# A change to a kernel

A Trainium2 kernel in raw Bass for eight cores. Each change is traced through the code before it is run; then its result is given, and at the end why.

## The inputs

From the reference program:

~~~python
kernel_name = 'mk_conv_seq_d2_conv_nchw512_66f062'
~~~

The reference program's inputs, by name, type and shape, before any split over the cores:

~~~text
x: float32 [8, 512, 32, 32]
L0_conv_gn_w: float32 [512]
L0_conv_gn_b: float32 [512]
L0_conv_qkv_w: float32 [1536, 512]
L0_conv_qkv_b: float32 [1536]
L0_conv_proj_w: float32 [512, 512]
L0_conv_proj_b: float32 [512]
L1_conv_w_qkv: float32 [512, 1536]
L1_conv_b_qkv: float32 [1536]
L1_conv_w_proj: float32 [512, 512]
L1_conv_b_proj: float32 [512]
~~~

## The kernel

This version passes the check below.

~~~python
from contextlib import ExitStack
import concourse.bass as bass
from concourse import mybir
F32 = mybir.dt.float32
F32R = mybir.dt.float32r
ALU = mybir.AluOpType
ACT = mybir.ActivationFunctionType
AX_X = mybir.AxisListType.X
P = 128
LAYERS = 2
HEADS = 8
PAIRS = HEADS // 2
BANK = 512
GROUPS = 32
EPS = 1e-6
HI, LO = 0, 1
QUAD = 32
K_ORDER = (0, 2, 1, 3)
STEPS = 8 * PAIRS
SLOTS = 3
QUARTERS = 4 * PAIRS
BY_PE = 1
SHUFFLED = QUARTERS - BY_PE
def schedule(layer):
    items = [[] for _ in range(STEPS)]
    for p in range(PAIRS):
        for quarter in range(4):
            step = 8 * p + 2 * quarter + 5
            for part in range(2):
                if step + 2 + part < STEPS - 1:
                    items[step + 2 + part].append(("proj", p, quarter, part))
    for step, item in ((0, ("v", 0, 1)), (1, ("v", 0, 2)), (1, ("v", 0, 3)), (2, ("k", 1, 0)),
                       (3, ("k", 1, 1)), (3, ("q", 1, 0)), (4, ("q", 1, 1)), (5, ("v", 1, 0)), (6, ("v", 1, 1)), (8, ("v", 1, 2)),
                       (10, ("k", 2, 0)), (12, ("k", 2, 1)), (14, ("q", 2, 0)), (16, ("v", 1, 3)), (18, ("q", 2, 1)),
                       (20, ("k", 3, 0)), (22, ("k", 3, 1)), (22, ("q", 3, 0)), (24, ("q", 3, 1))):
        items[step].append(item)
    for p in range(PAIRS):
        for quarter in range(4):
            step = 8 * p + 2 * quarter + 5
            if step < STEPS - 1:
                items[step].append(("pv", p, quarter))
    return items
FIRST_K, FIRST_Q, SECOND_K = ("k", 0, 0), ("q", 0, 0), ("k", 0, 1)
BETWEEN = [("q", 0, 1), ("v", 0, 0)]
END_A = [("pv", 3, 1), ("turn", 60), ("proj", 3, 0, 0), ("turn", 61), ("proj", 3, 0, 1), ("turn", 62), ("turn", 63),
         ("proj", 3, 1, 0), ("proj", 3, 1, 1)]
END_B = [("pv", 3, 3), ("pv", 3, 2)]
END_C = [("proj", 3, 3, 0), ("proj", 3, 3, 1), ("proj", 3, 2, 0), ("proj", 3, 2, 1)]
WEIGHTS = [("k", 1, 0), ("q", 1, 1), ("v", 2, 3), ("v", 3, 4), ("o", 0, 5), ("k", 2, 6), ("q", 2, 8), ("o", 1, 11),
           ("k", 3, 13), ("o", 2, 18), ("q", 3, 19), ("v", 4, 20), ("v", 5, 21), ("k", 4, 24), ("q", 4, 25), ("o", 3, 27)]
def group_banks():
    order = [(0, ("norm", "mean")), (0, ("norm", "var")), (0, FIRST_K), (0, FIRST_Q), (0, SECOND_K)]
    for layer in range(LAYERS):
        order += [(layer, key) for key in BETWEEN]
        order += [(layer, key) for step in schedule(layer) for key in step]
        order += [(layer, key) for key in END_A + END_B + END_C]
        if layer + 1 < LAYERS:
            order += [(layer + 1, FIRST_K), (layer + 1, FIRST_Q), (layer + 1, SECOND_K)]
    return {key: n % 2 for n, key in enumerate(found for found in order if found[1][0] != "turn")}
def build(nc, x, w, b, gn, pb, y):
    C, T = x.shape
    KC = C // P
    D = C // HEADS
    SCALE = float(D) ** -0.5
    HALF = T // 2
    NC8 = T // P
    NB = T // QUAD
    assert D == 64 and KC == 4 and PAIRS == 4 and HALF == BANK and NC8 == 8
    with ExitStack() as ctx:
        def sb(name, shape, dt=F32):
            return ctx.enter_context(nc.sbuf_tensor(name, shape, dt))
        def sem(name):
            return ctx.enter_context(nc.semaphore(name))
        xs = sb("xs", [P, 2, KC, T], F32R)
        acc = sb("acc", [P, KC, T])
        wt = {n: sb(f"w_{n}", [P, 2, KC, P], F32R) for n in "qk"}
        wv = sb("w_v", [P, 2, KC, 2 * P], F32R)
        wo = [sb(f"w_o{i}", [P, 2, KC, P], F32R) for i in range(2)]
        stage = [sb(f"w_stage{i}", [P, KC, P]) for i in range(2)]
        qs = sb("q_heads", [P, 2, T])
        ks = sb("k_heads", [P, 2, T])
        vst = sb("v_pixels", [P, PAIRS, NC8, P])
        probs = [sb(f"probs{i}", [P, T]) for i in range(3)]
        blocks = [sb(f"probs_blocks{i}", [P, NB, 2, 2, QUAD]) for i in range(2)]
        pt = [sb(f"probs_t{i}", [P, NC8, 4, 2, 2 * QUAD]) for i in range(2)]
        o_sum = sb("o_sum", [P, 2, 256])
        o_hi = sb("o_hi", [P, 2, 256], F32R)
        ident = sb("ident", [P, P])
        o_lo = sb("o_lo", [P, 2, 256], F32R)
        averager = sb("averager", [P, P])
        bias = sb("bias", [P, LAYERS * PAIRS, 3])
        gnw = sb("gnw", [P, KC])
        gnb = sb("gnb", [P, KC])
        oscale = sb("oscale", [P, LAYERS])
        obias = sb("obias", [P, LAYERS, KC])
        stats = sb("stats", [P, KC, 2, 6])
        moments = sb("moments", [P, KC, 2])
        gmean = sb("gmean", [P, KC])
        cvar = sb("cvar", [P, KC])
        rstd = sb("rstd", [P, KC])
        power = sb("power", [P, KC])
        coef_a = sb("coef_a", [P, KC])
        coef_b = sb("coef_b", [P, KC])
        neg_max = sb("neg_max", [P, 2])
        row_sum = sb("row_sum", [P, 2])
        row_inv = sb("row_inv", [P, 8])
        ps_s = [ctx.enter_context(nc.psum_tensor(f"ps_scores{i}", [P, T], F32)) for i in range(SLOTS)]
        ps_m = [ctx.enter_context(nc.psum_tensor(f"ps_small{i}", [P, BANK], F32)) for i in range(2)]
        scores_ready = sem("scores_ready")
        max_ready = sem("max_ready")
        exp_done = sem("exp_done")
        inv_ready = sem("inv_ready")
        probs_ready = sem("probs_ready")
        blocks_ready = sem("blocks_ready")
        landed = [sem(f"landed{i}") for i in range(2)]
        pt_used = sem("pt_used")
        turned_out = [sem(f"turned_out_{name}") for name in ("act", "dve")]
        small_free = [sem(f"small_free{i}") for i in range(2)]
        to_act = sem("to_act")
        to_dve = sem("to_dve")
        o_out = sem("o_out")
        o_split = sem("o_split")
        act_own = sem("act_own")
        w_first = [sem(f"w_first{n}") for n in range(4)]
        stage_ready = [sem(f"stage_ready{i}") for i in range(2)]
        stage_used = [sem(f"stage_used{i}") for i in range(2)]
        w_hi = sem("w_hi")
        w_ready = {n: sem(f"w_ready_{n}") for n in "qkvo"}
        acc_ready = [sem(f"acc_ready{c}") for c in range(KC)]
        acc_done = sem("acc_done")
        out_ready = sem("out_ready")
        stored = sem("stored")
        dve_own = sem("dve_own")
        moments_ready = sem("moments_ready")
        var_ready = sem("var_ready")
        rstd_ready = sem("rstd_ready")
        coef_ready = sem("coef_ready")
        x_ready = [sem(f"x_ready{n}") for n in range(2)]
        x_hi = sem("x_hi")
        x_split = [[sem(f"x_split{half}_{n}") for n in range(2)] for half in range(2)]
        params = sem("params")
        const_ready = sem("const_ready")
        pool_own = sem("pool_own")
        bank = group_banks()
        steps = [schedule(layer) for layer in range(LAYERS)]
        KINDS = "qkvo"
        halves = [slice(0, HALF), slice(HALF, T)]
        OUTPUT = [halves[0], slice(3 * 256, T), slice(HALF, 3 * 256)]
        FIRST_W = [("k", 0), ("q", 0), ("v", 0), ("v", 1)]
        raw = blocks[0][:].rearrange("p j h b i -> p (j h b i)").rearrange("p (c t) -> p c t", c=KC)
        def hi_count(layer, half, c):
            return (2 * layer + half) * KC + c + 1
        def late(c):
            return c // (KC // 2)
        def first_w(n):
            return pt[0][:].rearrange("p c a h i -> p (c a h i)")[:, n * BANK:(n + 1) * BANK].rearrange("p (k m) -> p k m", k=KC)
        def w_tile(kind, pair, part):
            if kind == "v":
                return wv[:, part, :, pair % 2 * P:(pair % 2 + 1) * P]
            return wo[pair % 2][:, part] if kind == "o" else wt[kind][:, part]
        def passes(layer):
            used = [found for found in WEIGHTS if found[1] < PAIRS or layer + 1 < LAYERS]
            return [(len(WEIGHTS) * layer + n, *found) for n, found in enumerate(used)]
        every_pass = [(n, kind, layer * PAIRS + pair) for layer in range(LAYERS) for n, kind, pair, _ in passes(layer)]
        def load_stage(queue, n):
            found = [(kind, g) for m, kind, g in every_pass if m == n]
            for kind, g in found:
                queue.dma_start(stage[n % 2][:].rearrange("p k m -> p (k m)"), w[g, :, KINDS.index(kind), :]).then_inc(stage_ready[n % 2], 16)
        def landings(g):
            return 16 * 16 * len([n for n in range(g + 1) if n % QUARTERS < SHUFFLED and n % 2 == g % 2])
        def probs_of(u):
            return ks[:, 0, :] if u == 2 * STEPS - 1 else probs[u % 3][:]
        def turned_slot(layer, u):
            return ps_s[(2 * layer * STEPS + u + 1) % SLOTS]
        def turned_from(layer, u, half):
            return turned_slot(layer, u)[:, halves[half]].rearrange("p (c a i) -> p c a i", c=4, a=4)
        def turned_place(u, half):
            b, h = u // 2 % 2, u % 2
            return pt[u // 4 % 2][:, 4 * half:4 * half + 4, :, h, b * QUAD:(b + 1) * QUAD]
        def quarter_cols(quarter):
            return slice(quarter * 256, (quarter + 1) * 256)
        block = ctx.enter_context(nc.Block())
        @block.sync
        def _(sp):
            for c in range(KC):
                for half in range(2):
                    sp.dma_start(acc[:, c, halves[half]], x[c * P:(c + 1) * P, halves[half]]).then_inc(acc_ready[c], 16)
            for n, (kind, pair) in enumerate(FIRST_W):
                sp.dma_start(first_w(n).rearrange("p k m -> p (k m)"), w[pair, :, KINDS.index(kind), :]).then_inc(w_first[n], 16)
            sp.dma_start(bias[:], b.rearrange("t p j -> p t j")).then_inc(params, 16)
            sp.dma_start(gnw[:], gn[0]).then_inc(params, 16)
            sp.dma_start(gnb[:], gn[1]).then_inc(params, 16)
            sp.dma_start(obias[:], pb.rearrange("l p c -> p l c")).then_inc(params, 16)
            for n in range(2):
                load_stage(sp, n)
            def shuffle(g):
                sp.wait_ge(blocks_ready, 1).then_inc(blocks_ready, -1)
                if g > 1:
                    sp.wait_ge(pt_used, max(g - 1, g // QUARTERS * QUARTERS))
                for a in range(4):
                    for to in range(4):
                        sp.dma_start(pt[g % 2][to * QUAD:(to + 1) * QUAD, :, a, :, :].rearrange("p c h i -> p c (h i)"),
                                     blocks[g % 2][a * QUAD:(a + 1) * QUAD, to:NB:4, :, :, :].rearrange("p j h b i -> p j (h b i)")).then_inc(landed[g % 2], 16)
            for layer in range(LAYERS):
                for n in range(SHUFFLED):
                    shuffle(layer * QUARTERS + n)
            for pixels in OUTPUT:
                for c in range(KC):
                    sp.wait_ge(out_ready, 1).then_inc(out_ready, -1)
                    sp.dma_start(y[c * P:(c + 1) * P, pixels], acc[:, c, pixels]).then_inc(stored, 16)
            sp.wait_ge(stored, len(OUTPUT) * KC * 16)
        @block.tensor
        def _(pe):
            holder = {}
            def start_small(layer, key):
                n = bank[layer, key]
                pe.wait_ge(small_free[n], 1).then_inc(small_free[n], -1)
                holder[n] = (layer, key)
                return ps_m[n]
            def emptied(layer, key):
                if holder[bank[layer, key]] == (layer, key):
                    pe.wait_ge(small_free[bank[layer, key]], 1)
            def project_qk(layer, key):
                kind, pair, half = key
                fresh = kind == "k" and pair == 0
                if half == 0:
                    pe.wait_ge(w_ready[kind], 1).then_inc(w_ready[kind], -1)
                out = start_small(layer, key)
                if fresh:
                    terms = [(wl, HI, k) for k in range(KC) for wl in (HI, LO)] + [(HI, LO, k) for k in K_ORDER]
                else:
                    terms = [(wl, xl, k) for k in K_ORDER for wl, xl in ((HI, HI), (HI, LO), (LO, HI))]
                for n, (wl, xl, k) in enumerate(terms):
                    if fresh and xl == LO:
                        pe.wait_ge(x_split[half][late(k)], 1).then_inc(x_split[half][late(k)], -1)
                    elif fresh and wl == HI:
                        pe.wait_ge(x_hi, hi_count(layer, half, k))
                    last = nc.tensor.matmul(out[:], wt[kind][:, wl, k, :], xs[:, xl, k, halves[half]], start=n == 0, stop=n == len(terms) - 1)
                last.then_inc(to_act, 1)
            def project_v(layer, key):
                _, two, n = key
                if n == 0:
                    pe.wait_ge(w_ready["v"], 2).then_inc(w_ready["v"], -2)
                out = start_small(layer, key)
                terms = [(wl, xl, k) for k in K_ORDER for wl, xl in ((HI, HI), (LO, HI), (HI, LO))]
                for i in range(2):
                    pixels = slice((2 * n + i) * P, (2 * n + i + 1) * P)
                    for m, (wl, xl, k) in enumerate(terms):
                        last = nc.tensor.matmul(out[:, i * 256:(i + 1) * 256], xs[:, xl, k, pixels], wv[:, wl, k, :], start=m == 0, stop=m == len(terms) - 1)
                last.then_inc(to_act, 1)
            def scores(layer, step):
                p, qb = divmod(step, NC8)
                if qb == 0:
                    for key in (("k", p, 0), ("k", p, 1), ("q", p, 0)):
                        emptied(layer, key)
                if qb == NC8 // 2:
                    emptied(layer, ("q", p, 1))
                first = 2 * (layer * STEPS + step)
                if first + 1 >= SLOTS:
                    pe.wait_ge(exp_done, first + 2 - SLOTS)
                for half in range(2):
                    for h in range(2):
                        rows = slice(h * D, (h + 1) * D)
                        last = nc.tensor.matmul(ps_s[(first + h) % SLOTS][:, halves[half]], qs[rows, p % 2, qb * P:(qb + 1) * P], ks[rows, p % 2, halves[half]],
                                                start=True, stop=True)
                        if half == 1:
                            last.then_inc(scores_ready, 1)
            def turn_unit(layer, u):
                n = 2 * layer * STEPS + u
                pe.wait_ge(probs_ready, n + 1)
                if u % 4 < 3:
                    pe.wait_ge(exp_done, n + 2)
                else:
                    for done in turned_out:
                        pe.wait_ge(done, 4 * layer + 1)
                for half in range(2):
                    for c in range(4 * half, 4 * half + 4):
                        last = nc.tensor.transpose(turned_slot(layer, u)[:, c * P:(c + 1) * P], probs_of(u)[:, c * P:(c + 1) * P], ident[:])
                    last.then_inc(to_dve if half else to_act, 1)
            def attend(layer, key):
                _, p, quarter = key
                n = 4 * p + quarter
                if n < SHUFFLED:
                    pe.wait_ge(landed[quarter % 2], landings(QUARTERS * layer + n))
                else:
                    for done in turned_out:
                        pe.wait_ge(done, 4 * (layer + 1))
                out = start_small(layer, key)
                for c in range(NC8):
                    for h in range(2):
                        last = nc.tensor.matmul(out[h * D:(h + 1) * D, 0:256], vst[:, p, c, h * D:(h + 1) * D], pt[quarter % 2][:, c, :, h, :].rearrange("p a (b i) -> p b a i", b=2),
                                                start=c == 0, stop=c == NC8 - 1)
                last.then_inc(to_act, 1)
            def project_out(layer, key):
                _, p, quarter, part = key
                if quarter == 0 and part == 0:
                    pe.wait_ge(w_ready["o"], 1).then_inc(w_ready["o"], -1)
                if part == 0:
                    pe.wait_ge(o_split, 1).then_inc(o_split, -1)
                out = start_small(layer, key)
                for i in range(2):
                    for n, (wl, o) in enumerate(((HI, o_hi), (HI, o_lo), (LO, o_hi))):
                        last = nc.tensor.matmul(out[:, i * 256:(i + 1) * 256], wo[p % 2][:, wl, 2 * part + i, :], o[:, quarter % 2, :], start=n == 0, stop=n == 2)
                last.then_inc(to_dve, 1)
            def group_mean(key):
                pe.wait_ge(moments_ready, 1).then_inc(moments_ready, -1)
                out = start_small(0, key)
                nc.tensor.matmul(out[:, 0:2 * KC], averager[:], moments[:].rearrange("p c s -> p (c s)"), start=True, stop=True).then_inc(to_dve, 1)
            def group_var(key):
                pe.wait_ge(moments_ready, 1).then_inc(moments_ready, -1)
                out = start_small(0, key)
                nc.tensor.matmul(out[:, 0:KC], averager[:], cvar[:], start=True, stop=True).then_inc(to_dve, 1)
            def run(layer, key):
                if key[0] in "qk":
                    project_qk(layer, key)
                elif key[0] == "v":
                    project_v(layer, key)
                elif key[0] == "turn":
                    turn_unit(layer, key[1])
                elif key[0] == "pv":
                    attend(layer, key)
                else:
                    project_out(layer, key)
            pe.wait_ge(const_ready, 1)
            group_mean(("norm", "mean"))
            group_var(("norm", "var"))
            for key in (FIRST_K, FIRST_Q, SECOND_K):
                run(0, key)
            for layer in range(LAYERS):
                scores(layer, 0)
                for key in BETWEEN:
                    run(layer, key)
                for step in range(STEPS):
                    if step + 1 < STEPS:
                        scores(layer, step + 1)
                    for key in steps[layer][step]:
                        run(layer, key)
                for key in END_A + END_B + END_C:
                    run(layer, key)
                if layer + 1 < LAYERS:
                    for key in (FIRST_K, FIRST_Q, SECOND_K):
                        run(layer + 1, key)
        @block.scalar
        def _(act):
            def bias_at(layer, pair, j):
                return bias[:, layer * PAIRS + pair, j:j + 1]
            def own(instruction):
                instruction.then_inc(act_own, 1)
                act.wait_ge(act_own, 1).then_inc(act_own, -1)
            def exps(layer, u):
                n = 2 * layer * STEPS + u
                act.wait_ge(max_ready, 1).then_inc(max_ready, -1)
                nc.scalar.activation(probs_of(u), ps_s[n % SLOTS][:], ACT.Exp, bias=neg_max[:, u % 2:u % 2 + 1],
                                     accum_out=row_sum[:, u % 2:u % 2 + 1]).then_inc(exp_done, 1)
            def keep_qk(layer, key):
                kind, pair, half = key
                n = bank[layer, key]
                act.wait_ge(to_act, 1).then_inc(to_act, -1)
                nc.scalar.activation((qs if kind == "q" else ks)[:, pair % 2, halves[half]], ps_m[n][:], ACT.Identity, bias=bias_at(layer, pair, "qk".index(kind)),
                                     scale=SCALE if kind == "q" else 1.0).then_inc(small_free[n], 1)
            def keep_v(layer, key):
                _, two, i = key
                n = bank[layer, key]
                act.wait_ge(to_act, 1).then_inc(to_act, -1)
                nc.scalar.activation(vst[:, 2 * two:2 * two + 2, 2 * i:2 * i + 2, :].rearrange("p r c m -> p c r m"),
                                     ps_m[n][:].rearrange("p (c r m) -> p c r m", c=2, r=2), ACT.Copy).then_inc(small_free[n], 1)
            def keep_o(layer, key):
                _, p, quarter = key
                n = bank[layer, key]
                act.wait_ge(to_act, 1).then_inc(to_act, -1)
                act.sem_inc(pt_used, 1)
                nc.scalar.activation(o_hi[:, quarter % 2, :], ps_m[n][:, 0:256], ACT.Identity, bias=bias_at(layer, p, 2))
                own(nc.scalar.activation(o_sum[:, quarter % 2, :], ps_m[n][:, 0:256], ACT.Identity, bias=bias_at(layer, p, 2)))
                act.sem_inc(small_free[n], 1)
                act.sem_inc(o_out, 1)
            def keep_turned(layer, u):
                act.wait_ge(to_act, 1).then_inc(to_act, -1)
                nc.scalar.activation(turned_place(u, 0), turned_from(layer, u, 0), ACT.Copy).then_inc(turned_out[0], 1)
            def take(layer, key):
                if key[0] in "qk":
                    keep_qk(layer, key)
                elif key[0] == "v":
                    keep_v(layer, key)
                elif key[0] == "pv":
                    keep_o(layer, key)
                elif key[0] == "turn":
                    keep_turned(layer, key[1])
            def finish(layer, pixels, c):
                act.wait_ge(acc_done, 1).then_inc(acc_done, -1)
                nc.scalar.activation(acc[:, c, pixels], acc[:, c, pixels], ACT.Identity, bias=obias[:, layer, c:c + 1],
                                     scale=oscale[:, layer:layer + 1]).then_inc(out_ready if layer + 1 == LAYERS else x_ready[late(c)], 1)
            def normalise(half, c):
                nc.scalar.activation(raw[:, c, halves[half]], acc[:, c, halves[half]], ACT.Identity, bias=coef_b[:, c:c + 1], scale=coef_a[:, c:c + 1]).then_inc(x_ready[late(c)], 1)
            def round_w(kind, pair, source):
                nc.scalar.activation(w_tile(kind, pair, HI), source, ACT.Copy).then_inc(w_hi, 1)
            def next_stage(n):
                act.wait_ge(stage_used[n % 2], 1).then_inc(stage_used[n % 2], -1)
                load_stage(act, n + 2)
            for n, (kind, pair) in enumerate(FIRST_W):
                act.wait_ge(w_first[n], 16)
                round_w(kind, pair, first_w(n))
            act.wait_ge(coef_ready, 1)
            for half in range(2):
                for c in range(KC):
                    normalise(half, c)
            for key in (FIRST_K, FIRST_Q, SECOND_K):
                take(0, key)
            for layer in range(LAYERS):
                before = BETWEEN
                for step in range(STEPS):
                    inputs = [key for key in before if key[0] in "qkv"]
                    exps(layer, 2 * step)
                    for key in inputs[:1]:
                        take(layer, key)
                    exps(layer, 2 * step + 1)
                    for key in inputs[1:] + [key for key in before if key[0] == "pv"]:
                        take(layer, key)
                    for n, kind, pair, at in passes(layer):
                        if at + 1 == step:
                            next_stage(n)
                    for n, kind, pair, at in passes(layer):
                        if at == step:
                            act.wait_ge(stage_ready[n % 2], 16).then_inc(stage_ready[n % 2], -16)
                            round_w(kind, pair, stage[n % 2][:])
                    before = steps[layer][step]
                for key in before + END_A:
                    take(layer, key)
                for c in range(KC):
                    finish(layer, halves[0], c)
                for key in END_B:
                    take(layer, key)
                for pixels in (halves[1:] if layer + 1 < LAYERS else OUTPUT[1:]):
                    for c in range(KC):
                        finish(layer, pixels, c)
                if layer + 1 < LAYERS:
                    for key in (FIRST_K, FIRST_Q, SECOND_K):
                        take(layer + 1, key)
        @block.vector
        def _(dve):
            def own(instruction):
                instruction.then_inc(dve_own, 1)
                dve.wait_ge(dve_own, 1).then_inc(dve_own, -1)
            def maxima(layer, u):
                dve.wait_ge(scores_ready, 1).then_inc(scores_ready, -1)
                nc.vector.tensor_reduce(neg_max[:, u % 2:u % 2 + 1], ps_s[(2 * layer * STEPS + u) % SLOTS][:], AX_X, ALU.max, negate=True).then_inc(max_ready, 1)
            def inverse(layer, u):
                dve.wait_ge(exp_done, 2 * layer * STEPS + u + 1)
                nc.vector.reciprocal(row_inv[:, u % 8:u % 8 + 1], row_sum[:, u % 2:u % 2 + 1]).then_inc(inv_ready, 1)
            def turn(layer, u):
                if u >= 4 * SHUFFLED:
                    return
                g = layer * QUARTERS + u // 4
                if u % 4 == 0 and g > 1:
                    dve.wait_ge(landed[g % 2], landings(g - 2))
                dve.wait_ge(probs_ready, 2 * layer * STEPS + u + 1)
                done = nc.vector.transpose(blocks[g % 2][:, :, u % 2, u // 2 % 2, :], probs_of(u).rearrange("p (j i) -> p j i", i=QUAD))
                if u % 4 == 3:
                    done.then_inc(blocks_ready, 1)
            def add_projection(layer, key):
                _, p, quarter, part = key
                n = bank[layer, key]
                dve.wait_ge(to_dve, 1).then_inc(to_dve, -1)
                at = acc[:, 2 * part:2 * part + 2, quarter_cols(quarter)]
                add = nc.vector.tensor_tensor(at, ps_m[n][:].rearrange("p (c q) -> p c q", c=2), at, ALU.add)
                if p == PAIRS - 1 and quarter in ((1, 2, 3) if layer + 1 == LAYERS else (1, 2)):
                    own(add)
                    dve.sem_inc(small_free[n], 1)
                    dve.sem_inc(acc_done, 2)
                else:
                    add.then_inc(small_free[n], 1)
            def keep_turned(layer, u):
                dve.wait_ge(to_dve, 1).then_inc(to_dve, -1)
                nc.vector.tensor_copy(turned_place(u, 1), turned_from(layer, u, 1)).then_inc(turned_out[1], 1)
            def take(layer, key):
                if key[0] == "proj":
                    add_projection(layer, key)
                elif key[0] == "turn":
                    keep_turned(layer, key[1])
            def channel_stats(n):
                c, half = n // 2, n % 2
                nc.vector.bn_stats(stats[:, c, half, :], acc[:, c, half * HALF:(half + 1) * HALF]).then_inc(dve_own, 1)
            def channel_moments():
                dve.wait_ge(dve_own, 2 * KC).then_inc(dve_own, -2 * KC)
                for c in range(KC):
                    last = nc.vector.bn_aggr(moments[:, c, :], stats[:, c])
                last.then_inc(moments_ready, 1)
            def last_step():
                dve.wait_ge(dve_own, 1).then_inc(dve_own, -1)
            def group_mean():
                dve.wait_ge(to_dve, 1).then_inc(to_dve, -1)
                n = bank[0, ("norm", "mean")]
                own(nc.vector.tensor_copy(gmean[:], ps_m[n][:, 0:2 * KC].rearrange("p (c s) -> p c s", s=2)[:, :, 0]))
                dve.sem_inc(small_free[n], 1)
            def deviation():
                nc.vector.tensor_tensor(cvar[:], moments[:, :, 0], gmean[:], ALU.subtract).then_inc(dve_own, 1)
            def deviation_squared():
                last_step()
                nc.vector.tensor_tensor(cvar[:], cvar[:], cvar[:], ALU.mult).then_inc(dve_own, 1)
            def channel_variance():
                last_step()
                nc.vector.tensor_tensor(cvar[:], cvar[:], moments[:, :, 1], ALU.add).then_inc(moments_ready, 1)
            def group_variance():
                dve.wait_ge(to_dve, 1).then_inc(to_dve, -1)
                n = bank[0, ("norm", "var")]
                own(nc.vector.tensor_scalar(rstd[:], ps_m[n][:, 0:KC], EPS, None, ALU.add))
                dve.sem_inc(small_free[n], 1)
                dve.sem_inc(var_ready, 1)
            def coefficients():
                dve.wait_ge(rstd_ready, 1)
                nc.vector.tensor_tensor(coef_a[:], rstd[:], gnw[:], ALU.mult).then_inc(dve_own, 1)
                last_step()
                nc.vector.tensor_tensor(coef_b[:], gmean[:], coef_a[:], ALU.mult).then_inc(dve_own, 1)
                last_step()
                nc.vector.tensor_tensor(coef_b[:], gnb[:], coef_b[:], ALU.subtract).then_inc(coef_ready, 1)
            def split_first(half, c):
                nc.vector.tensor_scalar(xs[:, HI, c, halves[half]], acc[:, c, halves[half]], coef_a[:, c:c + 1], coef_b[:, c:c + 1],
                                        ALU.mult, ALU.add).then_inc(x_hi, 1)
            def split_hi(half, c):
                dve.wait_ge(x_ready[late(c)], 1).then_inc(x_ready[late(c)], -1)
                nc.vector.tensor_copy(xs[:, HI, c, halves[half]], acc[:, c, halves[half]]).then_inc(x_hi, 1)
            def rest_x(layer, half, c, source):
                dve.wait_ge(x_hi, hi_count(layer, half, c))
                nc.vector.tensor_tensor(xs[:, LO, c, halves[half]], source[:, c, halves[half]], xs[:, HI, c, halves[half]].bitcast(F32), ALU.subtract).then_inc(x_split[half][1], 1)
            nc.vector.memset(oscale[:, 0:1], 2.0 ** -0.5)
            own(nc.vector.memset(oscale[:, 1:2], 1.0))
            for n in range(2):
                dve.sem_inc(small_free[n], 1)
            for c in range(KC):
                dve.wait_ge(acc_ready[c], 32)
                channel_stats(2 * c)
                channel_stats(2 * c + 1)
            channel_moments()
            group_mean()
            deviation()
            deviation_squared()
            channel_variance()
            group_variance()
            dve.wait_ge(params, 64)
            coefficients()
            own(nc.vector.tensor_scalar(bias[:, :, 0], bias[:, :, 0], SCALE, None, ALU.mult))
            own(nc.vector.tensor_scalar(obias[:, 0, :], obias[:, 0, :], oscale[:, 0:1], None, ALU.mult))
            for half in range(2):
                for c in range(KC):
                    split_first(half, c)
                for c in range(KC // 2, KC):
                    dve.wait_ge(x_ready[1], 1).then_inc(x_ready[1], -1)
                    rest_x(0, half, c, raw)
            for layer in range(LAYERS):
                before = []
                for step in range(STEPS):
                    projections = [key for key in before if key[0] == "proj"]
                    maxima(layer, 2 * step)
                    if step:
                        inverse(layer, 2 * step - 1)
                        turn(layer, 2 * step - 2)
                    for key in projections:
                        add_projection(layer, key)
                    maxima(layer, 2 * step + 1)
                    inverse(layer, 2 * step)
                    if step:
                        turn(layer, 2 * step - 1)
                    before = steps[layer][step]
                inverse(layer, 2 * STEPS - 1)
                for key in before + END_A:
                    take(layer, key)
                if layer + 1 < LAYERS:
                    for c in range(KC):
                        split_hi(0, c)
                    for c in range(KC // 2, KC):
                        rest_x(layer + 1, 0, c, acc)
                for key in END_C:
                    take(layer, key)
                if layer + 1 < LAYERS:
                    for c in range(KC):
                        split_hi(1, c)
                    for c in range(KC // 2, KC):
                        rest_x(layer + 1, 1, c, acc)
        @block.gpsimd
        def _(pool):
            def own(instruction):
                instruction.then_inc(pool_own, 1)
                pool.wait_ge(pool_own, 1).then_inc(pool_own, -1)
            def scale_probs(layer, u):
                pool.wait_ge(inv_ready, 1).then_inc(inv_ready, -1)
                nc.gpsimd.tensor_tensor(probs_of(u), probs_of(u), row_inv[:, u % 8:u % 8 + 1].to_broadcast([P, T]), ALU.mult).then_inc(probs_ready, 1)
            def rest_x(layer, half, c, source):
                pool.wait_ge(x_hi, hi_count(layer, half, c))
                nc.gpsimd.tensor_tensor(xs[:, LO, c, halves[half]], source[:, c, halves[half]], xs[:, HI, c, halves[half]].bitcast(F32), ALU.subtract).then_inc(x_split[half][0], 1)
            def rest_w(kind, pair, source):
                pool.wait_ge(w_hi, 1).then_inc(w_hi, -1)
                own(nc.gpsimd.tensor_tensor(w_tile(kind, pair, LO), source, w_tile(kind, pair, HI).bitcast(F32), ALU.subtract))
                pool.sem_inc(w_ready[kind], 1)
            def rest_o(quarter):
                pool.wait_ge(o_out, 1).then_inc(o_out, -1)
                nc.gpsimd.tensor_tensor(o_lo[:, quarter % 2, :], o_sum[:, quarter % 2, :], o_hi[:, quarter % 2, :].bitcast(F32), ALU.subtract).then_inc(o_split, 1)
            def inverse_root():
                pool.wait_ge(var_ready, 1).then_inc(var_ready, -1)
                nc.gpsimd.tensor_tensor(rstd[:], rstd[:], power[:], ALU.pow).then_inc(rstd_ready, 1)
            per_group = C // GROUPS
            own(nc.gpsimd.memset(ident[:], 0.0))
            nc.gpsimd.affine_select(out=ident[:], in_=ident[:], compare_op=ALU.not_equal, fill=1.0, base=0, pattern=[[-1, P]], channel_multiplier=1)
            own(nc.gpsimd.memset(averager[:], 1.0 / per_group))
            by_group = averager[:].rearrange("p (g m) -> p g m", m=per_group)
            own(nc.gpsimd.affine_select(out=by_group, in_=by_group, compare_op=ALU.is_ge, fill=0.0, base=0,
                                        pattern=[[-per_group, P // per_group], [0, per_group]], channel_multiplier=1))
            nc.gpsimd.affine_select(out=by_group, in_=by_group, compare_op=ALU.is_ge, fill=0.0, base=per_group - 1,
                                    pattern=[[per_group, P // per_group], [0, per_group]], channel_multiplier=-1).then_inc(const_ready, 1)
            own(nc.gpsimd.memset(power[:], -0.5))
            inverse_root()
            for n, (kind, pair) in enumerate(FIRST_W[:2]):
                rest_w(kind, pair, first_w(n))
            for half in range(2):
                for c in range(KC // 2):
                    pool.wait_ge(x_ready[0], 1).then_inc(x_ready[0], -1)
                    rest_x(0, half, c, raw)
            for n, (kind, pair) in enumerate(FIRST_W[2:]):
                rest_w(kind, pair, first_w(2 + n))
            for layer in range(LAYERS):
                before = []
                for step in range(STEPS):
                    scale_probs(layer, 2 * step)
                    scale_probs(layer, 2 * step + 1)
                    for key in before:
                        if key[0] == "pv":
                            rest_o(key[2])
                    for n, kind, pair, at in passes(layer):
                        if at == step:
                            rest_w(kind, pair, stage[n % 2][:])
                            pool.sem_inc(stage_used[n % 2], 1)
                    before = steps[layer][step]
                for key in before + END_A:
                    if key[0] == "pv":
                        rest_o(key[2])
                if layer + 1 < LAYERS:
                    for c in range(KC // 2):
                        rest_x(layer + 1, 0, c, acc)
                for key in END_B:
                    rest_o(key[2])
                if layer + 1 < LAYERS:
                    for c in range(KC // 2):
                        rest_x(layer + 1, 1, c, acc)
def kernel(x, L0_conv_gn_w, L0_conv_gn_b, L0_conv_qkv_w, L0_conv_qkv_b, L0_conv_proj_w, L0_conv_proj_b,
           L1_conv_w_qkv, L1_conv_b_qkv, L1_conv_w_proj, L1_conv_b_proj):
    import numpy as np
    import concourse.bacc as bacc
    from concourse.bass_utils import run_bass_kernel_spmd
    B, C, H, W = x.shape
    pairs, d = HEADS // 2, C // HEADS
    def lay_in(w_in, w_out):
        q = np.asarray(w_in).reshape(C // P, P, pairs, 2, 3, d).transpose(2, 1, 4, 0, 3, 5).reshape(pairs, P, 3, C)
        o = np.asarray(w_out).reshape(pairs, P, 1, C)
        return np.concatenate([q, o], 2)
    def lay_bias(v):
        return np.asarray(v).reshape(pairs, 2, 3, d).transpose(0, 1, 3, 2).reshape(pairs, P, 3)
    def lay_channels(v):
        return np.asarray(v).reshape(C // P, P).T
    arrays = {
        "w": np.concatenate([lay_in(np.asarray(L0_conv_qkv_w).T, np.asarray(L0_conv_proj_w).T), lay_in(L1_conv_w_qkv, L1_conv_w_proj)]),
        "b": np.concatenate([lay_bias(L0_conv_qkv_b), lay_bias(L1_conv_b_qkv)]),
        "gn": np.stack([lay_channels(L0_conv_gn_w), lay_channels(L0_conv_gn_b)]),
        "pb": np.stack([lay_channels(L0_conv_proj_b), lay_channels(L1_conv_b_proj)]),
    }
    arrays = {k: np.ascontiguousarray(a) for k, a in arrays.items()}
    images = np.ascontiguousarray(np.asarray(x).reshape(B, C, H * W))
    cores = [{"x": images[i], **arrays} for i in range(B)]
    nc = bacc.Bacc("TRN2", target_bir_lowering=False, num_devices=1)
    aps = [nc.dram_tensor(n, a.shape, mybir.dt.from_np(a.dtype), kind="ExternalInput").ap() for n, a in cores[0].items()]
    y = nc.dram_tensor("y", (C, H * W), F32, kind="ExternalOutput").ap()
    build(nc, *aps, y)
    r = run_bass_kernel_spmd(nc, cores, core_ids=list(range(B)))
    return np.stack([r.results[i]["y"] for i in range(B)]).reshape(B, C, H, W)
~~~

## The check

Each version is built for the chip and then run in the instruction-level simulator with its race detector on. The run must end, and the outputs must be finite and agree with the reference within bounds. A version can fail by a data race, a semaphore race, a deadlock, NaN or inf, wrong values, a read of memory that it has not written, or a refusal by the build. The simulator fills memory that was never written with NaN and refuses most reads of bytes that still belong to an earlier tile.

## Change 1, to the kernel above

~~~diff
--- before.py
+++ after.py
@@ -29,10 +29,10 @@
             for part in range(2):
                 if step + 2 + part < STEPS - 1:
                     items[step + 2 + part].append(("proj", p, quarter, part))
-    for step, item in ((0, ("v", 0, 1)), (1, ("v", 0, 2)), (1, ("v", 0, 3)), (2, ("k", 1, 0)),
-                       (3, ("k", 1, 1)), (3, ("q", 1, 0)), (4, ("q", 1, 1)), (5, ("v", 1, 0)), (6, ("v", 1, 1)), (8, ("v", 1, 2)),
-                       (10, ("k", 2, 0)), (12, ("k", 2, 1)), (14, ("q", 2, 0)), (16, ("v", 1, 3)), (18, ("q", 2, 1)),
-                       (20, ("k", 3, 0)), (22, ("k", 3, 1)), (22, ("q", 3, 0)), (24, ("q", 3, 1))):
+    for step, item in ((0, ("v", 0, 1)), (1, ("v", 0, 2)), (2, ("v", 0, 3)), (2, ("k", 1, 0)), (3, ("k", 1, 1)), (4, ("q", 1, 0)),
+                       (5, ("v", 1, 0)), (6, ("v", 1, 1)), (6, ("q", 1, 1)), (8, ("v", 1, 2)), (10, ("k", 2, 0)), (12, ("k", 2, 1)),
+                       (13, ("v", 1, 3)), (14, ("q", 2, 0)), (16, ("q", 2, 1)), (18, ("k", 3, 0)), (20, ("k", 3, 1)),
+                       (21, ("q", 3, 0)), (24, ("q", 3, 1))):
         items[step].append(item)
     for p in range(PAIRS):
         for quarter in range(4):
@@ -46,8 +46,14 @@
          ("proj", 3, 1, 0), ("proj", 3, 1, 1)]
 END_B = [("pv", 3, 3), ("pv", 3, 2)]
 END_C = [("proj", 3, 3, 0), ("proj", 3, 3, 1), ("proj", 3, 2, 0), ("proj", 3, 2, 1)]
-WEIGHTS = [("k", 1, 0), ("q", 1, 1), ("v", 2, 3), ("v", 3, 4), ("o", 0, 5), ("k", 2, 6), ("q", 2, 8), ("o", 1, 11),
-           ("k", 3, 13), ("o", 2, 18), ("q", 3, 19), ("v", 4, 20), ("v", 5, 21), ("k", 4, 24), ("q", 4, 25), ("o", 3, 27)]
+WEIGHTS = [("k", 1, 0), ("q", 1, 2), ("v", 2, 3), ("v", 3, 4), ("o", 0, 5), ("k", 2, 7), ("q", 2, 8), ("o", 1, 11),
+           ("k", 3, 13), ("q", 3, 17), ("o", 2, 18), ("v", 4, 20), ("v", 5, 21), ("k", 4, 24), ("q", 4, 25), ("o", 3, 27)]
+def split_order():
+    order = []
+    for layer in range(LAYERS):
+        order += [(layer, key, "dve") for key in (FIRST_K, FIRST_Q, SECOND_K)]
+        order += [(layer, key, "pool") for key in BETWEEN + [key for step in schedule(layer) for key in step] if key[0] in "qk"]
+    return order
 def group_banks():
     order = [(0, ("norm", "mean")), (0, ("norm", "var")), (0, FIRST_K), (0, FIRST_Q), (0, SECOND_K)]
     for layer in range(LAYERS):
@@ -77,9 +83,11 @@
         wv = sb("w_v", [P, 2, KC, 2 * P], F32R)
         wo = [sb(f"w_o{i}", [P, 2, KC, P], F32R) for i in range(2)]
         stage = [sb(f"w_stage{i}", [P, KC, P]) for i in range(2)]
-        qs = sb("q_heads", [P, 2, T])
-        ks = sb("k_heads", [P, 2, T])
+        qs = sb("q_heads", [P, 2, T], F32R)
+        ks = sb("k_heads", [P, 2, 2, T], F32R)
+        qk_sum = sb("qk_sum", [P, 2, BANK])
         vst = sb("v_pixels", [P, PAIRS, NC8, P])
+        last_probs = sb("probs_last", [P, T])
         probs = [sb(f"probs{i}", [P, T]) for i in range(3)]
         blocks = [sb(f"probs_blocks{i}", [P, NB, 2, 2, QUAD]) for i in range(2)]
         pt = [sb(f"probs_t{i}", [P, NC8, 4, 2, 2 * QUAD]) for i in range(2)]
@@ -119,6 +127,8 @@
         to_act = sem("to_act")
         to_dve = sem("to_dve")
         o_out = sem("o_out")
+        qk_out = {name: sem(f"qk_out_{name}") for name in ("pool", "dve")}
+        qk_split = {name: sem(f"qk_split_{name}") for name in ("pool", "dve")}
         o_split = sem("o_split")
         act_own = sem("act_own")
         w_first = [sem(f"w_first{n}") for n in range(4)]
@@ -143,6 +153,7 @@
         pool_own = sem("pool_own")
         bank = group_banks()
         steps = [schedule(layer) for layer in range(LAYERS)]
+        splits = split_order()
         KINDS = "qkvo"
         halves = [slice(0, HALF), slice(HALF, T)]
         OUTPUT = [halves[0], slice(3 * 256, T), slice(HALF, 3 * 256)]
@@ -150,6 +161,14 @@
         raw = blocks[0][:].rearrange("p j h b i -> p (j h b i)").rearrange("p (c t) -> p c t", c=KC)
         def hi_count(layer, half, c):
             return (2 * layer + half) * KC + c + 1
+        def split_place(layer, key):
+            return [place for place, found in enumerate(splits) if found[:2] == (layer, key)][0]
+        def split_done(place):
+            engine = splits[place][2]
+            return engine, len([found for found in splits[:place + 1] if found[2] == engine])
+        def qk_half(key, part):
+            kind, pair, half = key
+            return (qs[:, part] if kind == "q" else ks[:, pair % 2, part])[:, halves[half]]
         def late(c):
             return c // (KC // 2)
         def first_w(n):
@@ -169,7 +188,7 @@
         def landings(g):
             return 16 * 16 * len([n for n in range(g + 1) if n % QUARTERS < SHUFFLED and n % 2 == g % 2])
         def probs_of(u):
-            return ks[:, 0, :] if u == 2 * STEPS - 1 else probs[u % 3][:]
+            return last_probs[:] if u == 2 * STEPS - 1 else probs[u % 3][:]
         def turned_slot(layer, u):
             return ps_s[(2 * layer * STEPS + u + 1) % SLOTS]
         def turned_from(layer, u, half):
@@ -250,21 +269,21 @@
                 last.then_inc(to_act, 1)
             def scores(layer, step):
                 p, qb = divmod(step, NC8)
-                if qb == 0:
-                    for key in (("k", p, 0), ("k", p, 1), ("q", p, 0)):
-                        emptied(layer, key)
-                if qb == NC8 // 2:
-                    emptied(layer, ("q", p, 1))
+                used = [("k", p, 0), ("k", p, 1), ("q", p, 0)] if qb == 0 else [("q", p, 1)] if qb == NC8 // 2 else []
+                for key in used:
+                    engine, count = split_done(split_place(layer, key))
+                    pe.wait_ge(qk_split[engine], count)
                 first = 2 * (layer * STEPS + step)
                 if first + 1 >= SLOTS:
                     pe.wait_ge(exp_done, first + 2 - SLOTS)
                 for half in range(2):
-                    for h in range(2):
-                        rows = slice(h * D, (h + 1) * D)
-                        last = nc.tensor.matmul(ps_s[(first + h) % SLOTS][:, halves[half]], qs[rows, p % 2, qb * P:(qb + 1) * P], ks[rows, p % 2, halves[half]],
-                                                start=True, stop=True)
-                        if half == 1:
-                            last.then_inc(scores_ready, 1)
+                    for n, (ql, kl) in enumerate(((HI, HI), (HI, LO), (LO, HI))):
+                        for h in range(2):
+                            rows = slice(h * D, (h + 1) * D)
+                            last = nc.tensor.matmul(ps_s[(first + h) % SLOTS][:, halves[half]], qs[rows, ql, qb * P:(qb + 1) * P], ks[rows, p % 2, kl, halves[half]],
+                                                    start=n == 0, stop=n == 2)
+                            if half == 1 and n == 2:
+                                last.then_inc(scores_ready, 1)
             def turn_unit(layer, u):
                 n = 2 * layer * STEPS + u
                 pe.wait_ge(probs_ready, n + 1)
@@ -355,9 +374,16 @@
             def keep_qk(layer, key):
                 kind, pair, half = key
                 n = bank[layer, key]
+                place = split_place(layer, key)
                 act.wait_ge(to_act, 1).then_inc(to_act, -1)
-                nc.scalar.activation((qs if kind == "q" else ks)[:, pair % 2, halves[half]], ps_m[n][:], ACT.Identity, bias=bias_at(layer, pair, "qk".index(kind)),
-                                     scale=SCALE if kind == "q" else 1.0).then_inc(small_free[n], 1)
+                if place > 1:
+                    engine, count = split_done(place - 2)
+                    act.wait_ge(qk_split[engine], count)
+                for to in (qk_half(key, HI), qk_sum[:, place % 2, :]):
+                    done = nc.scalar.activation(to, ps_m[n][:], ACT.Identity, bias=bias_at(layer, pair, "qk".index(kind)), scale=SCALE if kind == "q" else 1.0)
+                own(done)
+                act.sem_inc(small_free[n], 1)
+                act.sem_inc(qk_out[splits[place][2]], 1)
             def keep_v(layer, key):
                 _, two, i = key
                 n = bank[layer, key]
@@ -471,6 +497,9 @@
             def keep_turned(layer, u):
                 dve.wait_ge(to_dve, 1).then_inc(to_dve, -1)
                 nc.vector.tensor_copy(turned_place(u, 1), turned_from(layer, u, 1)).then_inc(turned_out[1], 1)
+            def rest_qk(layer, key):
+                dve.wait_ge(qk_out["dve"], 1).then_inc(qk_out["dve"], -1)
+                nc.vector.tensor_tensor(qk_half(key, LO), qk_sum[:, split_place(layer, key) % 2, :], qk_half(key, HI).bitcast(F32), ALU.subtract).then_inc(qk_split["dve"], 1)
             def take(layer, key):
                 if key[0] == "proj":
                     add_projection(layer, key)
@@ -545,6 +574,8 @@
                 for c in range(KC // 2, KC):
                     dve.wait_ge(x_ready[1], 1).then_inc(x_ready[1], -1)
                     rest_x(0, half, c, raw)
+            for key in (FIRST_K, FIRST_Q, SECOND_K):
+                rest_qk(0, key)
             for layer in range(LAYERS):
                 before = []
                 for step in range(STEPS):
@@ -575,6 +606,8 @@
                         split_hi(1, c)
                     for c in range(KC // 2, KC):
                         rest_x(layer + 1, 1, c, acc)
+                    for key in (FIRST_K, FIRST_Q, SECOND_K):
+                        rest_qk(layer + 1, key)
         @block.gpsimd
         def _(pool):
             def own(instruction):
@@ -590,6 +623,9 @@
                 pool.wait_ge(w_hi, 1).then_inc(w_hi, -1)
                 own(nc.gpsimd.tensor_tensor(w_tile(kind, pair, LO), source, w_tile(kind, pair, HI).bitcast(F32), ALU.subtract))
                 pool.sem_inc(w_ready[kind], 1)
+            def rest_qk(layer, key):
+                pool.wait_ge(qk_out["pool"], 1).then_inc(qk_out["pool"], -1)
+                nc.gpsimd.tensor_tensor(qk_half(key, LO), qk_sum[:, split_place(layer, key) % 2, :], qk_half(key, HI).bitcast(F32), ALU.subtract).then_inc(qk_split["pool"], 1)
             def rest_o(quarter):
                 pool.wait_ge(o_out, 1).then_inc(o_out, -1)
                 nc.gpsimd.tensor_tensor(o_lo[:, quarter % 2, :], o_sum[:, quarter % 2, :], o_hi[:, quarter % 2, :].bitcast(F32), ALU.subtract).then_inc(o_split, 1)
@@ -616,10 +652,17 @@
             for n, (kind, pair) in enumerate(FIRST_W[2:]):
                 rest_w(kind, pair, first_w(2 + n))
             for layer in range(LAYERS):
-                before = []
+                before = BETWEEN
                 for step in range(STEPS):
+                    inputs = [key for key in before if key[0] in "qkv"]
                     scale_probs(layer, 2 * step)
+                    for key in inputs[:1]:
+                        if key[0] in "qk":
+                            rest_qk(layer, key)
                     scale_probs(layer, 2 * step + 1)
+                    for key in inputs[1:]:
+                        if key[0] in "qk":
+                            rest_qk(layer, key)
                     for key in before:
                         if key[0] == "pv":
                             rest_o(key[2])
~~~

### Trace

1. The diff, hunk by hunk.
 - `schedule`: moves ("v",0,3) to step 2, q(1,0) to 4, q(1,1) to 6, v(1,3) to 13, q(2,1) to 16, k(3,0)/k(3,1)/q(3,0) to 18/20/21.
 - `WEIGHTS`: q1 at 2, k2 at 7, q3 at 17, now ahead of o2. `split_order` is new.
 - Buffers: `qs` becomes F32R indexed by part (HI/LO), not by pair; `ks` is F32R [P,2,2,T]; `qk_sum` and `last_probs` are new.
 - Semaphores `qk_out`, `qk_split`, per engine; helpers `split_place`, `split_done`, `qk_half`; `probs_of(63)` moves out of `ks`.
 - PE `scores`: waits on `qk_split` instead of `emptied`; three terms per half and head.
 - ACT `keep_qk`: two activations, a slot wait, `own`, two increments. DVE and Pool gain `rest_qk`; the Pool loop starts from `BETWEEN`.

2. Space, in bytes per partition.
 - xs 32768, acc 16384, wt 8192, wv 8192, wo 8192, stage 4096: 77824.
 - qs 8192, ks 16384, qk_sum 4096, vst 16384, last_probs 4096, probs 12288: 139264.
 - blocks 32768, pt 32768: 204800.
 - o_sum, o_hi, o_lo 6144, ident and averager 1024: 211968.
 - Small ones: bias 96, gnw+gnb 32, oscale 8, obias 32, stats 192, moments 32, six of 16 make 96, neg_max+row_sum+row_inv 48: 536. Total 212504.
 - The Trainium skill (SBUF) gives about 208 KiB usable, 212992. The margin is a few hundred bytes. Padding each small one to 32 bytes makes the total 212704, which still fits. It is tight; padding to 64 would not fit, but nothing printed asks for that.

3. Does losing the pair index on `qs` let q of the next pair overwrite q still in use? PE runs `scores(step+1)` before the items of `step`. Half 0 serves qb 0..3, half 1 serves qb 4..7.
 - q(1,0), item 4: issued after scores(5); half 0 of pair 0 was last read at step 3.
 - q(1,1), item 6: after scores(7), the last reader of half 1.
 - q(2,0), item 14: after scores(15); last reader 11. q(2,1), item 16: after scores(17); last reader 15, and scores(16..19) use half 0 only.
 - q(3,0), item 21: last reader 19. q(3,1), item 24: after scores(25); last reader 23.
 - ACT writes only after `to_act`, raised by the projection's last matmul. The Trainium skill (TensorE) says matmuls start and complete in program order, so the earlier reads are over. Pool's LO write follows through `qk_out`. For q(1,1), its placement at 6, behind scores(7), is what makes this hold.

4. `ks` keeps pair%2. k(2,0), item 10, is after scores(11); pair 0 ended at 7. k(3,0), item 18, follows pair 1's end at 15. FIRST_K of layer 1 follows all of pair 2. The write of the last probabilities now goes to `last_probs`, written by `exps(63)` before Pool scales it and PE turns it.

5. Are the `qk_split` counts aligned? Places per layer: 0 k00, 1 q00, 2 k01 (dve); 3 q01, 4 k10, 5 k11, 6 q10, 7 q11, then k20, k21, q20, q21, k30, k31, q30, q31 to place 15 (pool). Layer 1 starts at 16.
 - scores(0) waits for dve 3. scores(4) waits for pool 1. scores(8) waits for k10, k11, q10: pool 2, 3, 4. scores(12) waits for 5.
 - Pool visits keys by `inputs[:1]` then `inputs[1:]`, the same list order as ACT, and at most one q/k lies in each step. Order agrees with `splits`; no q/k is at step 31, so none is left over.
 - Counts are only raised, by one engine each, so no other increment can meet a wait wrongly. `qk_out` has one producer and one consumer.

6. `qk_sum` slot reuse: place 2 waits for dve 1, place 3 for dve 2, place 4 for dve 3, place 5 for pool 1, place 16 for pool 12, place 17 for pool 13, place 18 for dve 4. Each names the reader of the same slot. `own(done)` covers the second activation; the HI activation lies ahead of it on a strict FIFO engine, so `qk_out` follows both. The same wait also precedes `small_free`, so PSUM is released after both reads.

7. Score matmuls: for each half, terms HI·HI, HI·LO, LO·HI with `start=n == 0`, `stop=n == 2`. The two heads use row tiles 0 and 64, but slots `(first + h) % SLOTS` are different tensors, hence different banks; one group per bank, so no clearing of the other's bits. `scores_ready` rises at half 1, n 2, after every term of that head. Both operands are F32R; shapes [64,128] and [64,512]. Writers round into F32R, and `bitcast(F32)` is used for the subtraction, whose two SBUF inputs both start at partition 0.

8. Weight overwrites. ACT rounds at a step after taking that step's `before`.
 - q1 at 2: q(0,1) taken at step 0. v2 at 3: v(0,3), item 2, is taken at step 3 before the rounding. q2 at 8: q(1,1) taken at 7. k3 at 13: k(2,1) taken at 13, earlier in the step. q3 at 17: q(2,1) taken at 17, earlier. q4 at 25: q(3,1) taken at 25, earlier.
 - Uses follow: q(1,0) at 4, k(2,0) at 10, q(3,0) at 21, v(1,0) at 5 after v3 at 4.
 - Stage loads: n=3 is loaded at step 3, after `stage_used` of n=1 from Pool step 2, and used at 4; n=9 is loaded at 12 and used at 17; n=10 at 14 and used at 18.

9. Can the added waits close a cycle? At Pool step s, `rest_qk` of `inputs[0]` sits before `scale_probs(2s+1)`. It needs ACT's take, after `exps(2s)` and before `exps(2s+1)`, and PE's items of s-1, which follow scores(s).
 - ACT's slot wait is for a place in an earlier step s' ≤ s-1. Pool there needs at most `inverse(2s'+1)`, in DVE step s'+1 after `maxima(2s'+2)`, whose scores are issued ahead of those items.
 - Tightest: scores(16) waits for q(2,0), item 14, split in Pool step 15 after `scale_probs(30)`. That needs `inverse(30)`, after `maxima(31)` from scores(15) and the projection proj(0,3,1) of item 14. All are issued before scores(16).
 - Step 21 has proj(1,3,0), q(3,0), pv(2,0): pv waits for the bank of proj, freed in DVE step 22 after `turn(42)`, whose `scale_probs(42)` is first in Pool step 21. It advances.
 - Layer 1 start: ACT's place 18 waits for dve 4, raised after DVE's `rest_x` for half 1, which needs only `finish` results that ACT issued earlier.

10. Did `emptied` guard anything else? Layer 1's scores write slots 1 and 2. Slot 1 held turn 63; `attend` for quarter 15 has waited for both `turned_out` counts earlier on PE. vst of v(0,3) is read by pv(0,0) at 5; k(1,1) takes v(0,3)'s bank through `small_free`, so that ACT write has landed.

11. Weighing: nothing fails in the printed lines. The riskiest new access is the overwrite of the single-pair `qs`, closed by q(1,1) at step 6 behind scores(7) and by `to_act`. Residual risk is the narrow space margin, a few hundred bytes at most. The forecast is a pass.

Verdict before the run: it passes the check (chance of passing: 84 in 100).

### Result

The version passed the check. It also gave the right result on a Trainium2 chip.

## Why change 1 passed

A near version deadlocked:

~~~text
DeadlockException: Deadlock detected!
simulate(): machine quiescent with 5 timeline(s) still parked — deadlock:
  Core 0: DVE waits for PE, PE waits for PL, PL waits for DVE.
  Core 0: DVE is stuck at I-4723 (EventSemaphore, just before kernel.py:471): scores_ready (Sem100) is 0 and must be >= 1. PE I-1389 (Matmult, kernel.py:283) would add 1, but comes 11 instructions after I-1378, where PE is stuck; 95 more instructions would add to it.
[cut]
~~~

From that version to this one:

~~~diff
--- before.py
+++ after.py
@@ -655,7 +655,11 @@
                 before = BETWEEN
                 for step in range(STEPS):
+                    inputs = [key for key in before if key[0] in "qkv"]
                     scale_probs(layer, 2 * step)
+                    for key in inputs[:1]:
+                        if key[0] in "qk":
+                            rest_qk(layer, key)
                     scale_probs(layer, 2 * step + 1)
-                    for key in before:
+                    for key in inputs[1:]:
                         if key[0] in "qk":
                             rest_qk(layer, key)
~~~

The order inside each Pool step is the delicate place. PE issues `scores(layer, step + 1)` before the items of `step`, so scores(16) stands at step 15 and waits in `qk_split` for q(2,0), an item of step 14. Pool splits that half in its step 15. The new lines put `rest_qk` for `inputs[:1]` after `scale_probs(layer, 2 * step)` and before `scale_probs(layer, 2 * step + 1)`, so the split needs `inverse(30)`, which DVE runs after `maxima(31)`, from scores(15).

The near version ran both `scale_probs` first. `scale_probs(31)` needs `inverse(31)`, which DVE runs in step 16 after `maxima(32)`, and that needs scores(16): DVE waits for PE, PE for Pool, Pool for DVE, as the message says. Its counts fit: `scores_ready` gains 2 per step, 128 over both layers; the one named Matmult and "95 more" make 96 still to come, so 32 were given, those of scores(0) to scores(15). The message does not name the semaphore PE is stuck on; `qk_split` at scores(16) follows from the code. The deciding rule comes from the code's order of waits on each queue. The version's correct chip run is stated in the result.

The trace in hindsight. Step 9 decided it: it picks scores(16) as the tightest wait and finds `rest_qk` ahead of `scale_probs(31)`, the very point where the near version stopped. One false phrase stands there, harmless to the verdict: for place 18 it says dve 4 "needs only `finish` results that ACT issued earlier". DVE must also take the END_C projections through `to_dve`, and its fourth count is `rest_qk` of layer 1's first key, which waits for `qk_out["dve"]` from ACT's place 16. The recounted sums (212504 bytes, a few hundred spare), places, stage steps and banks agree with the code. The result settles the space doubt: the build accepted the kernel.

To carry over. When a change makes PE wait for work queued on Pool, check which `scale_probs` stand ahead of that work, and whether the reciprocals they wait for are queued on DVE behind a maximum of the very scores PE is holding back.
